# A change to a kernel

A Trainium2 kernel in raw Bass. Each change is traced through the code before it is run; then its result is given, and at the end why.

## The inputs

From the reference program:

~~~python
kernel_name = 'mk_adaln_ffn_d1_seqx_r2_1dd338'
~~~

The reference program's inputs, by name, type and shape:

~~~text
x: float32 [4, 1024, 512]
cond_512: float32 [4, 256]
L0_cond_W: float32 [1536, 512]
L0_cond_b: float32 [512]
L0_ffn_w1: float32 [2048, 512]
L0_ffn_b1: float32 [2048]
L0_ffn_w2: float32 [512, 2048]
L0_ffn_b2: float32 [512]
~~~

## The kernel

This version passes the check below. Parts that the changes do not touch are left out, as marked.

~~~python
from contextlib import ExitStack
import concourse.bass as bass
from concourse import mybir
ALU = mybir.AluOpType
ACT = mybir.ActivationFunctionType
AX = mybir.AxisListType
F32 = mybir.dt.float32
F32R = mybir.dt.float32r
F16 = mybir.dt.float16
I32 = mybir.dt.int32
I16 = mybir.dt.int16
I8 = mybir.dt.int8
U8 = mybir.dt.uint8
P = 128
TB = 512
EPS = 1e-8
LOWEST = -3.0e38
INT_EDGE = 2.0 ** 31
OFFSET = 1024.0
OFFSET_PAIR = 2.0 ** 73 * (1.0 + 25600.0 / 2 ** 23)
BANKS = 8
CONDB_AT, B1_AT = 64, 128
def adaln_quantized_ffn(nc, x, cond, cond_w, cond_b, w1, b1, w2, b2, out):
    B, S, D = x.shape
    C = cond.shape[1]
    F = w1.shape[0]
    T = B * S
    NB = T // TB
    KD = D // P
    FT = F // P
    TJ = TB // P
    KC = 2 * KD
    CK = C // P
    Q = P // 4
    SLOTS = NB // 2
    FQ = FT // 4
    WC = 4 * D
    HALF = TB // 2
    HB = FT * TB
    assert S == 2 * TB and D == TB and F == WC and NB == 2 * B == 2 * KD and NB % 4 == 0
    R = 32
    CG = P // R
    TQ = TB // R
# ... lines 44 to 51 left out
    end_rows = nc.dram_tensor("end_rows", [3 * D], F32, kind="Internal").ap()
    spill = nc.dram_tensor("hidden_spill", [SLOTS, P, HB], F32, kind="Internal").ap()
    with ExitStack() as ctx:
        def sb(name, shape, dt=F32, stack=ctx):
            return stack.enter_context(nc.sbuf_tensor(name, shape, dt))
        def sem(name):
            return ctx.enter_context(nc.semaphore(name))
# ... lines 59 to 97 left out
        with ExitStack() as first:
# ... lines 99 to 102 left out
            cw_lo = sb("cw_lo", [P, KD, D], F32R, first)
        hidden = sb("hidden", [P, SLOTS * HB])
        raw = hidden[:, 2 * HB:4 * HB]
        x_t = raw[:, (NB - 1) * KD * TB:NB * KD * TB].rearrange("p (k t) -> p k t", k=KD)
        cw_in = pool_r[:, 0:KD * D].rearrange("p (k o) -> p k o", k=KD)
# ... lines 108 to 118 left out
        FG, HK = FT // 2, KD // 2
        quarters = pool_q[:, :].bitcast(F16).rearrange("p (s f k q) -> p s f k q", s=4, f=FG, k=HK)
        W11, W12, W21, W22 = (w1_t[:, f * FG:(f + 1) * FG, k * HK:(k + 1) * HK, :] for f in range(2) for k in range(2))
        WS = [quarters[:, i] for i in range(4)]
        def x_quarters(m):
            halves = act_q[:, m * KD * TB:(m + 2) * KD * TB].rearrange("p (n h c) -> p n h c", n=2, h=2)
            return halves[:, 0, 0], halves[:, 1, 0], halves[:, 0, 1], halves[:, 1, 1]
        QT = HK * TB
        steps_h = steps[:, :, :, :].rearrange("p a b t -> p (a b t)")
        XS = [[act_q[:, 3 * KD * TB:3 * KD * TB + QT]] + [steps_h[:, i * QT:(i + 1) * QT] for i in range(1, 4)],
              [act_q[:, i * QT:(i + 1) * QT] for i in range(4)],
              [act_q[:, (4 + i) * QT:(5 + i) * QT] for i in range(4)]]
        PAIRS = [(2, 2, 3), (4, 0, 1), (6, 2, 3)]
        last_tiles_at = [(n, ft) for f in (2, 1) for ft in (FG - f, FT - f) for n in (NB - 2, NB - 1)]
        GROUPS = FG * len(PAIRS) - 2
# ... lines 134 to 140 left out
        bias_parts = steps[:, 0, 0:2, :].bitcast(F32).rearrange("p a b -> p (a b)")
        off2_b = bias_parts
        w_rows = [w_in[:, c % 2, :] for c in range(NB - 1)] + [x_in[:, 0, :]]
        w_hs = [w_h[c % 2] for c in range(NB - 1)] + [x_in[:, 1, WC // 2:WC].bitcast(F16)]
        bank = [ctx.enter_context(nc.psum_tensor(f"bank{i}", [P, 512], F32)) for i in range(BANKS)]
        XT = bank[0:4]
        REL = bank[4:8]
        R1, R2, R5 = (bank[0], bank[3], bank[6]), (bank[1], bank[4]), (bank[2], bank[5], bank[7])
        x0_landed = [sem(f"x0_landed{j}") for j in range(TJ)]
        x_landed = [sem("x_landed0"), sem("x_landed1")]
        cw_landed = [sem(f"cw_landed{k}") for k in range(KD)]
        rest_landed = sem("rest_landed")
        rows_landed = sem("rows_landed")
        b2_landed = sem("b2_landed")
        w_landed = [sem("w_landed0"), sem("w_landed1")]
        last_w_landed = sem("last_w_landed")
        zeroed = sem("zeroed")
        ident_ready = sem("ident_ready")
        dve_step = sem("dve_step")
        cols_turned = sem("cols_turned")
        cw_hi_ready = sem("cw_hi_ready")
        cw_lo_ready = sem("cw_lo_ready")
        x_turned = sem("x_turned")
        hi_ready = sem("hi_ready")
        lo_ready = sem("lo_ready")
        rel_done = sem("rel_done")
        rel_taken = sem("rel_taken")
        winv_ready = sem("winv_ready")
        sw_ready = sem("sw_ready")
        w_steps_ready = sem("w_steps_ready")
        w_h_ready = sem("w_h_ready")
        w_turned = [sem("w_turned0"), sem("w_turned1")]
        cols_taken = sem("cols_taken")
        cond_taken = sem("cond_taken")
        mean_ready = sem("mean_ready")
        bias_done = sem("bias_done")
        parts_ready = sem("parts_ready")
        top_ready = sem("top_ready")
        top_spread = sem("top_spread")
        last_peaked = sem("last_peaked")
        last_taken = sem("last_taken")
        s_in_known = sem("s_in_known")
        s_in_ready = sem("s_in_ready")
        qb_ready = sem("qb_ready")
        first_act_ready = sem("first_act_ready")
        s_h_ready = sem("s_h_ready")
        act_filled = sem("act_filled")
        hid_filled = sem("hid_filled")
        consts_ready = sem("consts_ready")
        w2s_ready = sem("w2s_ready")
        hs_ready = sem("hs_ready")
        fold_done = sem("fold_done")
        fold_taken = sem("fold_taken")
        scaled = sem("scaled")
        y_biased = sem("y_biased")
        y_scaled = sem("y_scaled")
        summed = sem("summed")
        act_q_ready = sem("act_q_ready")
        ends_ready = sem("ends_ready")
        ends_out = sem("ends_out")
        ends_landed = sem("ends_landed")
        ws_ready = sem("ws_ready")
        xs_ready = sem("xs_ready")
        pool_step = sem("pool_step")
        p_done = {i: sem(f"p{i}_done") for i in (1, 2, 3, 4, 5, 6, 7)}
        p1_kept = sem("p1_kept")
        p5_kept = sem("p5_kept")
        x_kept = sem("x_kept")
        c11_taken = sem("c11_taken")
        c12_taken = sem("c12_taken")
        c21_taken = sem("c21_taken")
        c22_taken = sem("c22_taken")
        h_done = sem("h_done")
        h_taken = sem("h_taken")
        spilled = [sem("spilled0"), sem("spilled1")]
        reloaded = [sem("reloaded0"), sem("reloaded1")]
        xres_landed = [sem("xres_landed0"), sem("xres_landed1")]
        s_quant_ready = sem("s_quant_ready")
        first_hid_ready = sem("first_hid_ready")
        hid_ready = sem("hid_ready")
        y_done = sem("y_done")
        y_taken = sem("y_taken")
        stored = [sem("stored0"), sem("stored1")]
        g = GROUPS
        last_banks = [R1[g % 3], R2[g % 2], R5[g % 3], R2[(g - 1) % 2], R1[(g - 2) % 3], R5[(g - 2) % 3], R1[g % 3],
                      R2[g % 2]]
        last_tiles = [(n, ft, to) for (n, ft), to in zip(last_tiles_at, last_banks)]
        last_pieces = [(j, bank[TJ + j], slice(0, D)) for j in range(TJ - 1)]
        last_pieces += [(TJ - 1, bank[BANKS - 1], slice(0, D // 2)), (TJ - 1, bank[0], slice(D // 2, D))]
        FOLDED = (2, 4, 6)
        PLAIN = [n for n in range(NB) if n not in FOLDED]
        SLOT = (0, 1, 2, 3, 1, 2, 3, 1)
        sums_h = hidden[:, 0:HB].bitcast(F16).rearrange("p (w s f c) -> p w s f c", w=2, s=4, f=FG)
        W2S = [sums_h[:, 0, i] for i in range(4)]
        HS = [sums_h[:, 1, i] for i in range(4)]
        B11, B12, B21, B22 = (w2_t[:, f * FG:(f + 1) * FG, c * HALF:(c + 1) * HALF] for f in range(2) for c in range(2))
        def hid_quarters(n):
            return [hid_q[n % 2][:, f * FG:(f + 1) * FG, t * HALF:(t + 1) * HALF] for t in range(2) for f in range(2)]
        out_rows = steps[:, :, :, :].rearrange("p a b t -> p (a b t)").bitcast(F32).rearrange("p (j d) -> p j d", d=D)
        BY_POOL = (0,) + FOLDED
        ROWS = {n: (0, 2, 1, 3) if n in FOLDED else (0, 1, 2, 3) for n in BY_POOL}
        FIRST = slice(0, HALF)
        LAST = slice(HALF, TB)
        F1, F5, F2, FV = (bank[0], bank[3]), bank[1], bank[2], bank[7]
        PRODUCTS = ("1a", "5a", "6a", "3a", "7a", "2a", "1b", "4a", "5b", "6b", "3b", "7b", "2b", "4b")
        TAKES = ("k1a", "k5a", "kxa", "c12a", "m12a", "c22a", "m22a", "c11a", "m11a", "k1b", "c21a", "m21a", "k5b",
                 "kxb", "c12b", "m12b", "c22b", "m22b", "c11b", "m11b", "c21b", "m21b")
        ROW_TAKES = ("m11a", "m21a", "m11b", "m21b")
        def products_to(n, name=None):
            return len(PRODUCTS) * FOLDED.index(n) + (PRODUCTS.index(name) + 1 if name else 0)
        def takes_to(n, name=None):
            return len(TAKES) * FOLDED.index(n) + (TAKES.index(name) + 1 if name else 0)
        HG = FG // 2
        folded_tiles = [h * HG + f + g * FG for h in range(2) for g in range(2) for f in range(HG)]
        ACT_TILES = [list(range(1, FT)), list(range(FG, FT))]
        ACT_TILES += [folded_tiles if n in FOLDED else list(range(FT)) for n in range(2, NB)]
        def tiles_to(n):
            return sum(len(tiles) for tiles in ACT_TILES[:n])
        block = ctx.enter_context(nc.Block())
        @block.sync
        def _(sp):
            def load_x(n, par):
                for c in range(CG):
                    sp.dma_start(x_in[c * R:(c + 1) * R, par, :].rearrange("i (q e) -> i q e", q=TQ),
                                 x_squares[n, c, :, :, :]).then_inc(x_landed[par], 16)
            def load_chunk(c):
                landed = w_landed[c % 2] if c < NB - 1 else last_w_landed
                if c < KD:
                    sp.dma_start(w_rows[c].rearrange("p (j d) -> p j d", j=4), w1_chunks[c]).then_inc(landed, 16)
                else:
                    sp.dma_start(w_rows[c], w2_chunks[c - KD]).then_inc(landed, 16)
            for j in range(TJ):
                sp.dma_start(x_in[:, 0, j * D:(j + 1) * D], x_blocks[0, :, j, :]).then_inc(x0_landed[j], 16)
            for k in range(1, KD):
                sp.dma_start(cw_in[:, k, :], cw_turned[0, :, k, :]).then_inc(cw_landed[k], 16)
            load_x(1, 1)
            for par in range(2):
                sp.sem_inc(spilled[par], 16)
            def turn_w(c):
                sp.wait_ge(w_h_ready, c + 1)
                if c < KD:
                    dst = w1_t[:, 4 * c:4 * c + 4, :, :].rearrange("p f k q -> p (f k) q")
                else:
                    dst = w2_t[:, :, (c - KD) * P:(c - KD + 1) * P]
                sp.dma_start_transpose(dst, w_hs[c]).then_inc(w_turned[c % 2], 16)
            for c in range(2):
                sp.wait_ge(x_turned, KD * (c + 1))
                load_x(c + 2, c)
                load_chunk(c)
            for n in range(1, NB - 1):
                if n + 3 < NB:
                    sp.wait_ge(x_turned, KD * (n + 2))
                    load_x(n + 3, (n + 1) % 2)
                if n == NB - 4:
                    sp.dma_start(cw_rest[:, 0:KD, :], cw_turned[1]).then_inc(rest_landed, 16)
                    sp.dma_start(cw_rest[:, KD:KC, :], cw_rows[:, 2 * KD:3 * KD, :]).then_inc(rest_landed, 16)
                    sp.dma_start(b2_units, b2.rearrange("(c p) -> p c", p=P), allow_slow_non_contiguous=True
                                 ).then_inc(b2_landed, 16)
                if n == NB - 3:
                    sp.wait_ge(x_turned, KD * (n + 2))
                    load_chunk(NB - 1)
                if n < NB - 2:
                    sp.wait_ge(w_steps_ready, 4 * n)
                    load_chunk(n + 1)
                turn_w(n - 1)
            turn_w(NB - 2)
            sp.wait_ge(w_turned[1], 16 * (NB // 2 - 1))
            turn_w(NB - 1)
            def spill_quarter(n, q):
                sp.dma_start(spill[n, :, q * 4 * TB:(q + 1) * 4 * TB],
                             hidden[:, n * HB + q * 4 * TB:n * HB + (q + 1) * 4 * TB]).then_inc(spilled[n % 2], 16)
            for n in range(2):
                for q in range(FQ):
                    sp.wait_ge(h_taken, BANKS + FT * n + 4 * (q + 1))
                    spill_quarter(n, q)
                    if n == 0 and q == 1:
                        sp.wait_ge(ends_ready, 1)
                        sp.dma_start(end_rows.rearrange("(h c p) -> p h c", p=P, h=3), ends[:, :, :],
                                     allow_slow_non_contiguous=True).then_inc(ends_out, 16)
                    if n == 1 and q == 0:
                        sp.wait_ge(ends_out, 16)
                        sp.dma_start(ends_b[:, :], end_rows[0:2 * D].partition_broadcast(P)).then_inc(ends_landed, 16)
                        sp.dma_start(off2_b, end_rows[2 * D:3 * D].partition_broadcast(P)).then_inc(ends_landed, 16)
            for par in range(2):
                sp.wait_ge(spilled[par], 16 + 16 * FQ)
            for half in range(2):
                sp.wait_ge(c11_taken, 4 * (half + 1))
                spill_quarter(2, half)
                sp.wait_ge(c12_taken, 4 * (half + 1))
                spill_quarter(3, half)
                sp.wait_ge(c21_taken, 4 * (half + 1))
                spill_quarter(2, 2 + half)
                sp.wait_ge(c22_taken, 4 * (half + 1))
                spill_quarter(3, 2 + half)
            def load_xres(i):
                sp.dma_start(x_res[:, i * WC:(i + 1) * WC].rearrange("p (j d) -> p j d", d=D), x_blocks[i + SLOTS]
                             ).then_inc(xres_landed[i % 2], 16)
            sp.wait_ge(p_done[4], 2 * FG)
            load_xres(0)
            sp.wait_ge(xres_landed[0], 16)
            load_xres(2)
            sp.wait_ge(h_done, 2 * FT + 8)
            load_xres(1)
            sp.wait_ge(xres_landed[1], 16)
            load_xres(3)
            for par in range(2):
                sp.wait_ge(spilled[par], 16 + 16 * FQ * SLOTS // 2)
            def reload(n):
                if n == SLOTS:
                    sp.wait_ge(first_hid_ready, 2 + FG)
                    sp.wait_ge(hid_ready, tiles_to(2))
                else:
                    sp.wait_ge(hid_ready, tiles_to({5: 3, 6: 4, 7: 5}[n]))
                for q in range(FQ):
                    sp.dma_start(hidden[:, SLOT[n] * HB + q * 4 * TB:SLOT[n] * HB + (q + 1) * 4 * TB],
                                 spill[n - SLOTS, :, q * 4 * TB:(q + 1) * 4 * TB]).then_inc(reloaded[n % 2], 16)
            def store(n):
                slot = n % SLOTS
                if n in BY_POOL:
                    sp.wait_ge(summed, TJ * (BY_POOL.index(n) + 1))
                else:
                    sp.wait_ge(y_taken, TJ * (n // 2 + 1))
                sp.dma_start(out_blocks[(n + SLOTS) % NB],
                             x_res[:, slot * WC:(slot + 1) * WC].rearrange("p (j d) -> p j d", d=D)
                             ).then_inc(stored[n % 2], 16)
            reload(SLOTS)
            for n in range(SLOTS):
                if n > 0:
                    reload(SLOTS + n)
                store(n)
                sp.wait_ge(stored[n % 2], 16 * (n // 2 + 1))
                sp.wait_ge(xres_landed[n % 2], 16 * (SLOTS // 2 + n // 2))
                sp.dma_start(x_res[:, n * WC:(n + 1) * WC].rearrange("p (j d) -> p j d", d=D), x_blocks[n]
                             ).then_inc(xres_landed[n % 2], 16)
            for n in range(SLOTS, NB - 1):
                store(n)
            for i, (j, _, cols) in enumerate(last_pieces):
                sp.wait_ge(y_taken, TJ * (NB // 2 - 1) + i + 1)
                sp.dma_start(out_blocks[SLOTS - 1, :, j, cols],
                             x_res[:, (SLOTS - 1) * WC + j * D + cols.start:(SLOTS - 1) * WC + j * D + cols.stop]
                             ).then_inc(stored[1], 16)
            sp.wait_ge(stored[0], 16 * SLOTS)
            sp.wait_ge(stored[1], 16 * (SLOTS - 1 + len(last_pieces)))
        @block.gpsimd
        def _(pool):
            pool.memset(ident[:, :], 0.0).then_inc(zeroed, 1)
            pool.memset(ident_h[:, :], 0.0).then_inc(zeroed, 1)
            pool.wait_ge(zeroed, 2)
            for m in (ident, ident_h):
                pool.affine_select(out=m[:, :], in_=m[:, :], compare_op=ALU.not_equal, fill=1.0, base=0,
                                   pattern=[[-1, P]], channel_multiplier=1).then_inc(ident_ready, 1)
            def fill(words, i, filled):
                pool.memset(words[:, i * 1024:(i + 1) * 1024], OFFSET_PAIR).then_inc(filled, 1)
            for n in range(1, NB):
                for k in range(KD):
                    pool.wait_ge(hi_ready, KD * n + k + 1)
                    pool.tensor_tensor(x_lo[:, n % 2, k, :], x_t[:, k, :], x_hi[:, n % 2, k, :].bitcast(F32),
                                       ALU.subtract).then_inc(lo_ready, 1)
                if n == 1:
                    fill(pool_r, 0, act_filled)
            pool.wait_ge(bias_done, 1)
            for i in range(2, 6):
                fill(pool_r, i, act_filled)
            pool.wait_ge(w_turned[1], 16 * (NB // 2 - 1))
            fill(pool_r, 1, act_filled)
            pool.wait_ge(qb_ready, 1)
            pool.wait_ge(w_turned[0], 16 * NB // 2)
            pool.wait_ge(w_h_ready, NB)
            for i in range(6, 8):
                fill(pool_r, i, act_filled)
            done = [0]
            def step(ins):
                done[0] += 1
                ins.then_inc(pool_step, 1)
                pool.wait_ge(pool_step, done[0])
            def sum_w(f):
                at = slice(2 * f, 2 * f + 2)
                step(pool.tensor_tensor(WS[0][:, at], W21[:, at], W22[:, at], ALU.add))
                step(pool.tensor_tensor(WS[1][:, at], WS[0][:, at], W11[:, at], ALU.subtract))
                pool.tensor_tensor(WS[2][:, at], W11[:, at], W21[:, at], ALU.subtract).then_inc(ws_ready, 1)
                pool.tensor_tensor(WS[3][:, at], W12[:, at], WS[1][:, at], ALU.subtract).then_inc(ws_ready, 1)
            def sum_x(i):
                x11, x12, x21, x22 = x_quarters(PAIRS[i][0])
                t1, t2, t3, t4 = XS[i]
                step(pool.tensor_tensor(t3, x22, x12, ALU.subtract))
                step(pool.tensor_tensor(t1, x12, x11, ALU.subtract))
                step(pool.tensor_tensor(t2, x22, t1, ALU.subtract))
                pool.tensor_tensor(t4, x21, t2, ALU.subtract).then_inc(xs_ready, 1)
            for par in range(2):
                pool.wait_ge(w_turned[par], 16 * KD // 2)
            pool.wait_ge(w_steps_ready, 4 * (NB - 1))
            pool.wait_ge(act_q_ready, 1)
            sum_w(0)
            sum_w(1)
            pool.wait_ge(act_q_ready, 3)
            pool.wait_ge(first_act_ready, KD + 1)
            sum_x(0)
            sum_w(2)
            sum_w(3)
            pool.wait_ge(act_q_ready, 5)
            pool.wait_ge(h_done, 2 * FT)
            sum_x(1)
            pool.wait_ge(act_q_ready, NB - 1)
            pool.wait_ge(p_done[4], FG)
# ... lines 445 to 453 left out
            for n in BY_POOL:
                pool.wait_ge(xres_landed[n % 2], 16 * (n // 2 + 1))
                for r, j in enumerate(ROWS[n]):
                    xs = x_res[:, n % SLOTS * WC + j * D:n % SLOTS * WC + (j + 1) * D]
                    if n in FOLDED:
                        pool.wait_ge(fold_taken, takes_to(n, ROW_TAKES[r]))
                    else:
                        pool.wait_ge(scaled, r + 1)
                    pool.tensor_tensor(xs, xs, out_rows[:, j, :], ALU.add).then_inc(summed, 1)
        @block.tensor
        def _(pe):
            pe.wait_ge(ident_ready, 2)
            def keep_warm(products, moving, free_bank):
                for _ in range(products):
                    pe.matmul(free_bank[:, 0:moving.shape[-1]], ident_h[:, :], moving, start=True, stop=True)
            def turned_by_pe(j, k):
                return pe.transpose(XT[k][:, j * P:(j + 1) * P],
                                    x_in[:, 0, j * D:(j + 1) * D].rearrange("p (r k) -> p k r", k=KD)[:, k, :],
                                    ident[:, :])
            def product(n, k, ot, w, v):
                return pe.matmul(REL[ot][:, :], w[:, k, ot * P:(ot + 1) * P], v[:, n % 2, k, :],
                                 start=(k == 0 and w is cw_hi and v is x_hi),
                                 stop=(k == KD - 1 and w is cw_lo))
            def relation(n, ot):
                pe.wait_ge(rel_taken, KD * (n - 1) + ot + 1)
                for k in range(KD):
                    if ot == 0:
                        pe.wait_ge(lo_ready, KD * n + k + 1)
                    for w, v in ((cw_hi, x_hi), (cw_hi, x_lo), (cw_lo, x_hi)):
                        mm = product(n, k, ot, w, v)
                mm.then_inc(rel_done, 1)
# ... lines 485 to 528 left out
            for k in range(KC):
                v = bias_in[:, k if k < KD else KD + (k - KD) % CK, :]
                mm = pe.matmul(XT[0][(k % 4) * Q:(k % 4 + 1) * Q, :], v, cw_rest[:, k, :],
                               start=(k < 4), stop=(k >= KC - 4))
# ... lines 533 to 544 left out
            def spread_top():
                pe.matmul(XT[0][:, 0:P], col[:, 0:1].to_broadcast([P, P]), ident[:, :], start=True, stop=True
                          ).then_inc(top_spread, 1)
# ... lines 548 to 555 left out
            def product1(n, ft):
                pe.wait_ge(h_taken, FT * n + ft + 1)
                for k in range(KD):
                    mm = pe.matmul(bank[ft % BANKS][:, :], w1_t[:, ft, k, :],
                                   act_q[:, bass.ds(n * (KD * TB) + k * TB, TB)],
                                   start=(k == 0), stop=(k == KD - 1))
                mm.then_inc(h_done, 1)
# ... lines 563 to 580 left out
            def part(i, G, w, v, to, start=False):
                for k in range(HK):
                    mm = pe.matmul(to[:, :], w[:, G % FG, k, :], v[:, k * TB:(k + 1) * TB],
                                   start=(start and k == 0), stop=(k == HK - 1),
                                   skip_group_check=not start)
                mm.then_inc(p_done[i], 1)
            def old_tile(b):
                return BANKS + FT + BANKS + b + 1
            def part1(G):
                x11, _, x21, _ = x_quarters(PAIRS[G // FG][0])
                if G % FG == 0:
                    pe.wait_ge(act_q_ready, 2 * (G // FG) + 3)
                if G < 3:
                    pe.wait_ge(h_taken, old_tile(3 * G))
                else:
                    pe.wait_ge(c21_taken, G - 2)
                part(1, G, W11, x11, R1[G % 3], start=True)
            def part2(G):
                _, _, x21, _ = x_quarters(PAIRS[G // FG][0])
                if G < 2:
                    pe.wait_ge(h_taken, old_tile(3 * G + 1))
                else:
                    pe.wait_ge(c11_taken, G - 1)
                part(2, G, W12, x21, R2[G % 2], start=True)
            def part5(G):
                pe.wait_ge(xs_ready, G // FG + 1)
                if G < FG and G % 2 == 0:
                    pe.wait_ge(ws_ready, G + 2)
                if G < 3:
                    pe.wait_ge(h_taken, old_tile((2, 5, 7)[G]))
                else:
                    pe.wait_ge(c12_taken, G - 2)
                part(5, G, WS[0], XS[G // FG][0], R5[G % 3], start=True)
            def part6(G):
                pe.wait_ge(p1_kept, G + 1)
                part(6, G, WS[1], XS[G // FG][1], R1[G % 3])
            def part7(G):
                pe.wait_ge(x_kept, G + 1)
                part(7, G, WS[2], XS[G // FG][2], R1[G % 3])
            def part3(G):
                pe.wait_ge(p5_kept, G + 1)
                part(3, G, WS[3], x_quarters(PAIRS[G // FG][0])[3], R5[G % 3])
            def part4(G):
                pe.wait_ge(c22_taken, G + 1)
                part(4, G, W22, XS[G // FG][3], R1[G % 3])
# ... lines 626 to 636 left out
            def plain_tile(n, ft, to):
                for k in range(KD):
                    mm = pe.matmul(to[:, :], w1_t[:, ft, k, :], act_q[:, (n * KD + k) * TB:(n * KD + k + 1) * TB],
                                   start=(k == 0), stop=(k == KD - 1))
                mm.then_inc(h_done, 1)
# ... lines 642 to 669 left out
            def product2(n, j, ft, y_bank, cols):
                return pe.matmul(y_bank[:, cols], hid_q[n % 2][:, ft, j * P:(j + 1) * P], w2_t[:, ft, cols],
                                 start=(ft == 0), stop=(ft == FT - 1))
            def folded(n):
                a11, a12, a21, a22 = hid_quarters(n)
                sums = 8 * FOLDED.index(n)
                def part2(i, a, b, to, start=False):
                    for f in range(FG):
                        mm = pe.matmul(to[:, 0:HALF], a[:, f, i * P:(i + 1) * P], b[:, f, :],
                                       start=(start and f == 0), stop=(f == FG - 1), skip_group_check=not start)
                    mm.then_inc(fold_done, 1)
                if n == FOLDED[0]:
                    pe.wait_ge(scaled, TJ)
                    pe.wait_ge(w2s_ready, 4)
                else:
                    pe.wait_ge(fold_taken, takes_to(n))
                pe.wait_ge(hid_ready, tiles_to(n + 1))
                part2(0, a11, B11, F1[0], start=True)
                pe.wait_ge(hs_ready, sums + 5)
# ... lines 689 to 714 left out
            for ft in range(FT):
                if ft > 0:
                    pe.wait_ge(hid_ready, ft)
                for j in range(TJ):
                    if ft == 0 and j % 2 == 0:
                        pe.wait_ge(first_hid_ready, j // 2 + 1)
                    mm = product2(0, j, ft, bank[j], slice(0, D))
                    if ft == FT - 1:
                        mm.then_inc(y_done, 1)
            for n in range(1, NB - 1):
# ... lines 725 to 727 left out
                for j in range(TJ):
# ... lines 729 to 734 left out
                    for ft in range(FT):
                        if j == 0 and n == 1 and ft < FG:
                            pe.wait_ge(first_hid_ready, 2 + ft + 1)
                        elif j == 0:
                            pe.wait_ge(hid_ready, tiles_to(n) + ACT_TILES[n].index(ft) + 1)
                        mm = product2(n, j, ft, bank[TJ + j % 3], slice(0, D))
                    mm.then_inc(y_done, 1)
            n = NB - 1
            pe.wait_ge(hid_ready, tiles_to(NB))
            for i, (j, y_bank, cols) in enumerate(last_pieces):
                if i == 0:
# ... lines 746 to 752 left out
        def _(act):
            def take_hi(n, k):
                act.wait_ge(x_turned, KD * n + k + 1)
                act.activation(x_hi[:, n % 2, k, :], XT[k][:, :] if n == 0 else x_t[:, k, :],
                               ACT.Copy, accum_out=xsum[:, n * KD + k:n * KD + k + 1]).then_inc(hi_ready, 1)
            def round_w(c):
                act.wait_ge(winv_ready, c + 1)
                act.wait_ge(w_h_ready, c)
                for j in range(4):
                    t = 0 if c >= KD else j
                    act.activation(w_steps[:, j * D:(j + 1) * D], w_rows[c][:, j * D:(j + 1) * D], ACT.Copy,
                                   scale=winv[:, c % 2 + c // (NB - 1), t:t + 1]).then_inc(w_steps_ready, 1)
            def cast_w(c):
                act.wait_ge(w_steps_ready, 4 * (c + 1))
                if c == NB - 1:
                    act.wait_ge(x_turned, KD * NB)
                elif c >= 2:
                    act.wait_ge(w_turned[c % 2], 16 * (c // 2))
                if c >= KD:
                    act.activation(w_hs[c], w_steps, ACT.Copy, accum_out=w2_sum[:, c - KD:c - KD + 1]
                                   ).then_inc(w_h_ready, 1)
                    return
                for j in range(4):
                    ins = act.activation(w_hs[c][:, j * D:(j + 1) * D], w_steps[:, j * D:(j + 1) * D], ACT.Copy,
                                         accum_out=w1_sum[:, 4 * c + j:4 * c + j + 1])
                ins.then_inc(w_h_ready, 1)
            act.dma_start(cw_in[:, 0, :], cw_turned[0, :, 0, :]).then_inc(cw_landed[0], 16)
            act.dma_start(cond_rows, cond.rearrange("b (k p) -> b k p", p=P)).then_inc(rows_landed, 16)
            act.dma_start(condb_rows, cond_b.rearrange("(k p) -> k p", p=P)).then_inc(rows_landed, 16)
            act.dma_start(b1_rows, b1.rearrange("(k p) -> k p", p=P)).then_inc(rows_landed, 16)
            for k in range(KD):
                act.wait_ge(cw_landed[k], 16)
                act.activation(cw_hi[:, k, :], cw_in[:, k, :], ACT.Copy).then_inc(cw_hi_ready, 1)
                take_hi(0, k)
            for n in range(NB - 1):
                for k in range(KD):
                    take_hi(n + 1, k)
                if n > 0:
                    round_w(n - 1)
                    cast_w(n - 1)
            round_w(NB - 2)
            cast_w(NB - 2)
            round_w(NB - 1)
            act.wait_ge(last_peaked, 1)
            act.activation(raw[:, (NB * KD - 1) * TB:NB * KD * TB], REL[KD - 1][:, :], ACT.Copy).then_inc(last_taken, 1)
            act.wait_ge(last_taken, 1)
            cast_w(NB - 1)
            act.wait_ge(s_in_ready, 1)
            def round_act(n):
                act.wait_ge(act_filled, (1, 6, 2, 3, 4, 5, 7, 8)[n])
                for k in range(KD):
                    at = slice((n * KD + k) * TB, (n * KD + k + 1) * TB)
                    ins = act.activation(act_low[:, at], raw[:, at], ACT.Identity, scale=s_in_inv[:, 0:1],
                                         bias=bias1_inv[:, k, n // 2:n // 2 + 1])
                ins.then_inc(act_q_ready, 1)
            for n in range(1, NB):
                round_act(n)
            def hidden_tile(slot, ft):
                return hidden[:, slot * HB + ft * TB:slot * HB + (ft + 1) * TB]
            def keep1(G):
                act.wait_ge(p_done[1], G + 1)
                act.activation(hidden_tile(PAIRS[G // FG][1], G % FG), R1[G % 3][:, :], ACT.Identity,
                               bias=qb1[:, G % FG:G % FG + 1]).then_inc(p1_kept, 1)
            def keep_x(G):
                act.wait_ge(p_done[6], G + 1)
                act.activation(hidden_tile(PAIRS[G // FG][2], G % FG), R1[G % 3][:, :], ACT.Identity,
                               bias=qb1[:, G % FG:G % FG + 1]).then_inc(x_kept, 1)
            def keep5(G):
                act.wait_ge(p_done[5], G + 1)
                act.activation(hidden_tile(PAIRS[G // FG][2], FG + G % FG), R5[G % 3][:, :], ACT.Identity,
                               bias=qb1[:, FG + G % FG:FG + G % FG + 1]).then_inc(p5_kept, 1)
            act.wait_ge(act_q_ready, NB - 1)
            act.wait_ge(qb_ready, 1)
            for G in range(GROUPS + 1):
                if G % FG == 0 and G > 0:
                    for par in range(2):
                        act.wait_ge(spilled[par], 16 + 16 * FQ * (G // FG))
                if G >= 1:
                    keep_x(G - 1)
                if G < GROUPS:
                    keep1(G)
                    keep5(G)
            act.wait_ge(s_h_ready, 1)
            act.activation(s_quant[:, :], s1[:, :], ACT.Copy, scale=s_h_inv[:, 0:1]).then_inc(s_quant_ready, 1)
            act.wait_ge(s_quant_ready, 1)
            for n in range(NB):
                if n < 2:
                    act.wait_ge(hid_filled, 4 * (n + 1))
                elif n - 2 in FOLDED:
                    act.wait_ge(fold_done, products_to(n - 2, PRODUCTS[-1]))
                else:
                    act.wait_ge(y_done, TJ * (PLAIN.index(n - 2) + 1))
                if n >= SLOTS:
                    act.wait_ge(reloaded[n % 2], 16 * FQ * ((n - SLOTS) // 2 + 1))
                for ft in ACT_TILES[n]:
                    act.activation(hid_low[n % 2][:, ft, :],
                                   hidden[:, SLOT[n] * HB + ft * TB:SLOT[n] * HB + (ft + 1) * TB],
                                   ACT.Copy, scale=s_quant[:, ft:ft + 1]).then_inc(hid_ready, 1)
        @block.vector
        def _(dve):
            done = [0]
            def step(ins):
                done[0] += 1
                ins.then_inc(dve_step, 1)
                dve.wait_ge(dve_step, done[0])
            def mark(ins):
                done[0] += 1
                ins.then_inc(dve_step, 1)
                return done[0]
            def take_lo(n, k):
                dve.wait_ge(hi_ready, KD * n + k + 1)
                dve.tensor_tensor(x_lo[:, n, k, :], XT[k][:, :], x_hi[:, n, k, :].bitcast(F32),
                                  ALU.subtract).then_inc(lo_ready, 1)
            def turn_x(n):
                dve.wait_ge(x_landed[n % 2], 16 * CG * ((n + 1) // 2))
                if n > 1:
                    dve.wait_ge(rel_done, KD * (n - 1))
                squares = x_in[:, n % 2, :].rearrange("p (q r k) -> p k q r", q=TQ, k=KD)
                for k in range(KD):
                    if n > 1:
                        dve.wait_ge(lo_ready, KD * (n - 1) + k + 1)
                    dve.transpose(x_t[:, k, :].rearrange("p (q i) -> p q i", i=R),
                                  squares[:, k, :, :]).then_inc(x_turned, 1)
            def take_relation(n, ot):
                dve.wait_ge(rel_done, KD * n + ot + 1)
                dve.tensor_scalar(raw[:, (n * KD + ot) * TB:(n * KD + ot + 1) * TB], REL[ot][:, :], 1.0, None,
                                  ALU.mult, ALU.max, accum_out=raw_max[:, n * KD + ot:n * KD + ot + 1]
                                  ).then_inc(rel_taken, 1)
            def scale_w(n):
                w2_rows = n >= KD
                cols = 1 if w2_rows else 4
                par = n % 2
                if n == NB - 1:
                    dve.wait_ge(last_w_landed, 16)
                else:
                    dve.wait_ge(w_landed[par], 16 * (n // 2 + 1))
                step(dve.tensor_reduce(wmax[:, par, 0:cols], w_rows[n].rearrange("p (j d) -> p j d", j=cols),
                                       AX.X, ALU.max, apply_absolute_value=True))
                step(dve.tensor_scalar(wmax[:, par, 0:cols], wmax[:, par, 0:cols], EPS, 1.0 / 127.0,
                                       ALU.max, ALU.mult))
                dve.tensor_copy(sw2[:, n - KD:n - KD + 1] if w2_rows else sw1[:, 4 * n:4 * n + 4],
                                wmax[:, par, 0:cols]).then_inc(sw_ready, 1)
                dve.reciprocal(winv[:, par + n // (NB - 1), 0:cols], wmax[:, par, 0:cols]).then_inc(winv_ready, 1)
            step(dve.memset(hmax[:, :], LOWEST))
            step(dve.memset(raw_max[:, :], LOWEST))
            def take_columns():
                dve.wait_ge(cols_turned, 1)
                turned = REL[KD - 1]
                dve.tensor_copy(cond_cols[:, :], turned[:, 0:CK * B]).then_inc(cond_taken, 1)
                dve.tensor_copy(condb_col[:, :], turned[:, CONDB_AT:CONDB_AT + KD])
                dve.tensor_copy(b1_col[:, :], turned[:, B1_AT:B1_AT + FT]).then_inc(cols_taken, 1)
            dve.wait_ge(ident_ready, 1)
            step(dve.tensor_reduce(fold[:, :], ident[:, :].rearrange("p (g q) -> p q g", q=Q)[:, 0:B, :],
                                   AX.X, ALU.add))
            for k in range(KD):
                dve.wait_ge(cw_landed[k], 16)
                dve.wait_ge(cw_hi_ready, k + 1)
                dve.tensor_tensor(cw_lo[:, k, :], cw_in[:, k, :], cw_hi[:, k, :].bitcast(F32), ALU.subtract
                                  ).then_inc(cw_lo_ready, 1)
                if k == 0:
                    take_columns()
                take_lo(0, k)
            step(dve.memset(rows[:, 0:(KD + CK) * Q], 0.0))
            dve.wait_ge(cond_taken, 1)
            step(dve.tensor_copy(bias_in[:, KD:KD + CK, 0:B], cond_cols[:, :].rearrange("p (k b) -> p k b", k=CK)))
            turn_x(1)
            for ot in range(KD):
                take_relation(0, ot)
            for n in range(1, NB - 1):
                turn_x(n + 1)
                take_relation(n, 0)
                if n == NB - 2:
                    halves = xsum[:, :].rearrange("p (b h k) -> p h k b", h=2, k=KD)
                    dve.wait_ge(hi_ready, NB * KD)
# ... lines 927 to 958 left out
            def scale_of(count, scale, inverse, ready):
                dve.wait_ge(top_spread, count)
                all_tops = XT[0][:, 0:P]
                step(dve.tensor_scalar(all_tops, all_tops, 1.0 / 255.0, EPS / 255.0, ALU.mult, ALU.max,
                                       accum_out=scale[:, :]))
                dve.reciprocal(inverse[:, :], scale[:, :]).then_inc(ready, 1)
                dve.wait_ge(ready, 1)
# ... lines 966 to 981 left out
            def rounded(value, as_int, kept):
                step(dve.tensor_copy(as_int, value))
                step(dve.tensor_scalar(kept, value, -INT_EDGE, INT_EDGE, ALU.max, ALU.min))
                step(dve.tensor_tensor(value, value, kept, ALU.subtract))
                step(dve.tensor_tensor(value, value, as_int, ALU.add))
# ... lines 987 to 994 left out
            def take_tile(at, y_bank, ft, taken):
                dve.tensor_scalar(hidden[:, at:at + TB], y_bank[:, :], qb1[:, ft:ft + 1], hmax[:, ft:ft + 1],
                                  ALU.add, ALU.max, accum_out=hmax[:, ft:ft + 1]).then_inc(taken, 1)
            def take_h(n):
                dve.wait_ge(h_taken, BANKS + FT * n)
                for ft in range(FT):
                    if n == 0 and ft == FT // 4:
                        dve.wait_ge(w_turned[1], 16 * NB // 2)
                    if n == 0 and ft == FT // 2:
                        dve.wait_ge(w_h_ready, NB)
                        dve.tensor_scalar(off2, w2_sum[:, :], -OFFSET, None, ALU.mult).then_inc(ends_ready, 1)
                    dve.wait_ge(h_done, FT * n + ft + 1)
                    take_tile(n * HB + ft * TB, bank[ft % BANKS], ft, h_taken)
            take_h(0)
            take_h(1)
            def add_tile(slot, ft, y_bank, taken):
                tile = hidden[:, slot * HB + ft * TB:slot * HB + (ft + 1) * TB]
                dve.tensor_tensor_reduce(tile, tile, y_bank[:, :], 1.0, hmax[:, ft:ft + 1], ALU.add, ALU.max,
                                         accum_out=hmax[:, ft:ft + 1]).then_inc(taken, 1)
            def take11(G):
                dve.wait_ge(p_done[2], G + 1)
                dve.wait_ge(p1_kept, G + 1)
                add_tile(PAIRS[G // FG][1], G % FG, R2[G % 2], c11_taken)
            def take12(G):
                dve.wait_ge(p_done[3], G + 1)
                dve.wait_ge(x_kept, G + 1)
                add_tile(PAIRS[G // FG][2], G % FG, R5[G % 3], c12_taken)
            def take22(G):
                dve.wait_ge(p_done[7], G + 1)
                dve.wait_ge(p5_kept, G + 1)
                add_tile(PAIRS[G // FG][2], FG + G % FG, R1[G % 3], c22_taken)
            def take21(G):
                dve.wait_ge(p_done[4], G + 1)
                take_tile(PAIRS[G // FG][1] * HB + (FG + G % FG) * TB, R1[G % 3], FG + G % FG, c21_taken)
            dve.wait_ge(h_taken, BANKS + 2 * FT)
            dve.wait_ge(act_q_ready, NB - 1)
            for G in range(GROUPS):
                if G % FG == 2 and G > FG:
                    for par in range(2):
                        dve.wait_ge(spilled[par], 16 + 16 * FQ * (G // FG))
                if G >= 2:
                    dve.wait_ge(c11_taken, G - 1)
# ... lines 1037 to 1049 left out
            for i, (n, ft, y_bank) in enumerate(last_tiles):
# ... lines 1051 to 1061 left out
                if i % 2 == 1:
                    dve.wait_ge(h_taken, BANKS + 2 * FT + i)
                take_tile((n - SLOTS) * HB + ft * TB, y_bank, ft, h_taken)
            dve.wait_ge(h_taken, BANKS + 2 * FT + 8)
            dve.wait_ge(c12_taken, GROUPS)
# ... lines 1067 to 1072 left out
            for cols in (slice(0, HALF), slice(HALF, TB)):
                dve.tensor_scalar(hid_low[0][:, 0, cols], hidden[:, cols], s1[:, 0:1], s_h_inv[:, 0:1],
                                  ALU.mult, ALU.mult).then_inc(first_hid_ready, 1)
            dve.wait_ge(ends_landed, 32)
            step(dve.tensor_scalar(s2_b, s2_b, s_h[:, 0:1], None, ALU.mult))
# ... lines 1078 to 1082 left out
            for ft in range(FG):
                dve.tensor_scalar(hid_low[1][:, ft, :], hidden[:, HB + ft * TB:HB + (ft + 1) * TB],
                                  s1[:, ft:ft + 1], s_h_inv[:, 0:1], ALU.mult, ALU.mult).then_inc(first_hid_ready, 1)
            dve.wait_ge(first_hid_ready, 2)
            dve.wait_ge(hid_ready, tiles_to(1))
            dve.tensor_tensor(W2S[0], B12, B11, ALU.subtract).then_inc(w2s_ready, 1)
            dve.wait_ge(w2s_ready, 1)
# ... lines 1090 to 1093 left out
            def finish0(j):
                y = bank[j][:, :]
                dve.wait_ge(y_done, j + 1)
                step(dve.tensor_tensor(y, y, b2_b, ALU.add))
                dve.tensor_tensor(out_rows[:, j, :], y, s2_b, ALU.mult).then_inc(scaled, 1)
            def add_bias(n, j):
                y = bank[TJ + j % 3][:, :]
                dve.wait_ge(y_done, TJ * PLAIN.index(n) + j + 1)
                dve.tensor_tensor(y, y, b2_b, ALU.add).then_inc(y_biased, 1)
            def scale_y(n, j):
                y = bank[TJ + j % 3][:, :]
                dve.wait_ge(y_biased, TJ * (n // 2) + j + 1)
                dve.tensor_tensor(y, y, s2_b, ALU.mult).then_inc(y_scaled, 1)
            def add_x(n, j):
                xs = x_res[:, n % SLOTS * WC + j * D:n % SLOTS * WC + (j + 1) * D]
                dve.wait_ge(xres_landed[1], 16 * (n // 2 + 1))
                dve.wait_ge(y_scaled, TJ * (n // 2) + j + 1)
                dve.tensor_tensor(xs, xs, bank[TJ + j % 3][:, :], ALU.add).then_inc(y_taken, 1)
            def finish(n, j):
                add_bias(n, j)
                scale_y(n, j)
                add_x(n, j)
            def sum_hidden(n, h):
# ... lines 1117 to 1119 left out
                count = 8 * FOLDED.index(n) + 4 * h
                dve.wait_ge(hid_ready, tiles_to(n) + FG * (h + 1))
                dve.wait_ge(fold_done, products_to(n))
                dve.tensor_tensor(t1, a21, a22, ALU.subtract).then_inc(hs_ready, 1)
# ... lines 1124 to 1128 left out
            def finish_folded(n):
                two = n == FOLDED[0]
                def keep(product, row, cols, r):
                    dve.wait_ge(fold_done, products_to(n, product))
                    dve.tensor_tensor(out_rows[:, row, cols], r[:, FIRST], b2_b[:, cols], ALU.add
                                      ).then_inc(fold_taken, 1)
                def result(name, product, row, cols, r, to, kept=None):
                    dve.wait_ge(fold_done, products_to(n, product))
                    if kept:
                        dve.wait_ge(fold_taken, takes_to(n, kept))
                    dve.tensor_tensor(to[:, FIRST], out_rows[:, row, cols] if kept else b2_b[:, cols], r[:, FIRST],
                                      ALU.add).then_inc(fold_taken, 1)
                    dve.wait_ge(fold_taken, takes_to(n, name))
                    dve.tensor_tensor(out_rows[:, row, cols], to[:, FIRST], s2_b[:, cols], ALU.mult
                                      ).then_inc(fold_taken, 1)
# ... lines 1144 to 1148 left out
                if two:
                    scale_y(n - 1, 2)
                else:
                    add_bias(n - 1, 3)
                keep("6a", 0, LAST, F1[0])
# ... lines 1154 to 1159 left out
                if two:
                    add_bias(n - 1, 3)
                else:
                    scale_y(n - 1, 3)
                result("c21a", "4a", 2, FIRST, F1[0], F1[0])
                keep("5b", 3, LAST, F5)
                if two:
                    scale_y(n - 1, 3)
                else:
                    add_x(n - 1, 3)
                keep("6b", 1, LAST, F1[1])
# ... lines 1171 to 1178 left out
            for n in range(1, NB - 1, 2):
# ... lines 1180 to 1183 left out
                sum_hidden(n + 1, 1)
                finish(n, 1 if n == 1 else 2)
                finish_folded(n + 1)
            dve.wait_ge(xres_landed[1], 16 * SLOTS)
            for i, (j, y_bank, cols) in enumerate(last_pieces):
                y = y_bank[:, cols]
                xs = x_res[:, (SLOTS - 1) * WC + j * D + cols.start:(SLOTS - 1) * WC + j * D + cols.stop]
                dve.wait_ge(y_done, TJ * (len(PLAIN) - 1) + i + 1)
                step(dve.tensor_tensor(y, y, b2_b[:, cols], ALU.add))
# ... lines 1193 to 1195 left out
_INS = ['x', 'cond_512', 'L0_cond_W', 'L0_cond_b', 'L0_ffn_w1', 'L0_ffn_b1', 'L0_ffn_w2', 'L0_ffn_b2']
def kernel(**inputs):
# ... lines 1198 to 1203 left out
    for name in _INS:
        a = _np.ascontiguousarray(inputs[name])
        arrays[f"in_{name}_dram"] = a
        args.append(nc.dram_tensor(f"in_{name}_dram", a.shape, _mybir.dt.from_np(a.dtype), kind="ExternalInput").ap())
    shape = inputs['x'].shape
    args.append(nc.dram_tensor("out_dram", shape, _mybir.dt.float32, kind="ExternalOutput").ap())
# ... lines 1210 to 1213 left out
~~~

## The check

Each version is built for the chip and then run in the instruction-level simulator with its race detector on. The run must end, and the outputs must be finite and agree with the reference within bounds. A version can fail by a data race, a semaphore race, a deadlock, NaN or inf, wrong values, a read of memory that it has not written, or a refusal by the build. The simulator fills memory that was never written with NaN and refuses most reads of bytes that still belong to an earlier tile. The race detector takes semaphore waits and drains, with what follows from them, as order. Queue order serves between TensorE's matmuls and transposes, except in the row-tile case below; on another engine it does not order a compute instruction's write after an earlier compute instruction's read, whatever the distance. It also counts as data races, when nothing orders them, two engines on one PSUM bank and 32-partition quadrant, reads included; two matmuls from different row tiles of one tiling mode into one bank and quadrant; and two Pool instructions in which different Q7 cores both read or both write the same 16 partitions, the cores being counted from each operand's start partition. A wait on an engine's compute instruction covers its earlier compute instructions. Most reads of SBUF or PSUM bytes last written under another tensor's name are refused, padding included.

## Change 1, to the kernel above

~~~diff
--- before.py
+++ after.py
@@ -345,15 +345,6 @@
             load_xres(3)
             for par in range(2):
                 sp.wait_ge(spilled[par], 16 + 16 * FQ * SLOTS // 2)
-            def reload(n):
-                if n == SLOTS:
-                    sp.wait_ge(first_hid_ready, 2 + FG)
-                    sp.wait_ge(hid_ready, tiles_to(2))
-                else:
-                    sp.wait_ge(hid_ready, tiles_to({5: 3, 6: 4, 7: 5}[n]))
-                for q in range(FQ):
-                    sp.dma_start(hidden[:, SLOT[n] * HB + q * 4 * TB:SLOT[n] * HB + (q + 1) * 4 * TB],
-                                 spill[n - SLOTS, :, q * 4 * TB:(q + 1) * 4 * TB]).then_inc(reloaded[n % 2], 16)
             def store(n):
                 slot = n % SLOTS
                 if n in BY_POOL:
@@ -363,10 +354,7 @@
                 sp.dma_start(out_blocks[(n + SLOTS) % NB],
                              x_res[:, slot * WC:(slot + 1) * WC].rearrange("p (j d) -> p j d", d=D)
                              ).then_inc(stored[n % 2], 16)
-            reload(SLOTS)
             for n in range(SLOTS):
-                if n > 0:
-                    reload(SLOTS + n)
                 store(n)
                 sp.wait_ge(stored[n % 2], 16 * (n // 2 + 1))
                 sp.wait_ge(xres_landed[n % 2], 16 * (SLOTS // 2 + n // 2))
@@ -835,6 +823,13 @@
             act.wait_ge(s_h_ready, 1)
             act.activation(s_quant[:, :], s1[:, :], ACT.Copy, scale=s_h_inv[:, 0:1]).then_inc(s_quant_ready, 1)
             act.wait_ge(s_quant_ready, 1)
+            def reload(n):
+                if n == SLOTS:
+                    act.wait_ge(first_hid_ready, 2 + FG)
+                act.wait_ge(hid_ready, tiles_to(n - SLOTS + 2))
+                for q in range(FQ):
+                    act.dma_start(hidden[:, SLOT[n] * HB + q * 4 * TB:SLOT[n] * HB + (q + 1) * 4 * TB],
+                                  spill[n - SLOTS, :, q * 4 * TB:(q + 1) * 4 * TB]).then_inc(reloaded[n % 2], 16)
             for n in range(NB):
                 if n < 2:
                     act.wait_ge(hid_filled, 4 * (n + 1))
@@ -848,6 +843,8 @@
                     act.activation(hid_low[n % 2][:, ft, :],
                                    hidden[:, SLOT[n] * HB + ft * TB:SLOT[n] * HB + (ft + 1) * TB],
                                    ACT.Copy, scale=s_quant[:, ft:ft + 1]).then_inc(hid_ready, 1)
+                if 0 < n <= SLOTS:
+                    reload(n - 1 + SLOTS)
         @block.vector
         def _(dve):
             done = [0]
~~~

### Trace

1. The diff, hunk by hunk.
   - Hunk 1 deletes `def reload(n)` from the SP block: waits on `first_hid_ready` and `hid_ready`, and four DMAs from `spill` into a slot of `hidden`, each adding 16 to `reloaded[n % 2]`.
   - Hunk 2 deletes the SP calls `reload(SLOTS)` and `reload(SLOTS + n)` in the store loop.
   - Hunk 3 defines `reload` in the ACT block with the same DMAs, and the wait index `tiles_to(n - SLOTS + 2)`.
   - Hunk 4 calls `reload(n - 1 + SLOTS)` after ACT's tiles of n = 1 to 4.

2. Numbers. D = TB = 512, so KD = 4, NB = 8, SLOTS = 4, WC = F = 2048, FT = 16, FG = 8, FQ = 4, HB = 8192 and GROUPS = 22. `ACT_TILES` has 15, 8, then 16 entries each. So `tiles_to(1..5)` is 15, 23, 39, 55, 71.

3. Are the new indices the old ones? n = 4 gives `tiles_to(2)` = 23; n = 5, 6, 7 give `tiles_to(3)`, `(4)`, `(5)` = 39, 55, 71, which matches the deleted `{5: 3, 6: 4, 7: 5}`. The calls run at n = 1, 2, 3, 4 and issue reloads 4, 5, 6, 7, each once. Same thresholds, same destinations.

4. Is each destination slot free? `SLOT = (0, 1, 2, 3, 1, 2, 3, 1)`.
   - Reload 4 writes slot 1. Its readers are ACT's tiles of n = 1 (`ft` 8 to 15) and DVE's `hidden[:, HB + ft * TB:...]` for `ft` 0 to 7. The waits `first_hid_ready >= 10` and `hid_ready >= 23` cover both.
   - Reload 5 writes slot 2 after 39, reload 6 slot 3 after 55: all 16 ACT reads of those slots have completed.
   - Reload 7 writes slot 1 again after 71, when the tiles of n = 4 have been read; those reads had waited for reload 4.
   ACT being the issuer gives no completion order for its own reads by itself, but the explicit `act.wait_ge(hid_ready, ...)` does. The write-after-read question closes for every slot.

5. Does the move lose the order after the spill writes in DRAM? SP's `sp.wait_ge(spilled[par], 16 + 16 * FQ * SLOTS // 2)` stays on SP, at 16 + 128 = 144, and reload no longer follows it. ACT has its own wait: in `for G in range(GROUPS + 1)`, at G = 8 and G = 16, `act.wait_ge(spilled[par], 16 + 16 * FQ * (G // FG))`. G = 16 gives 16 + 64 * 2 = 144, for both parities. The total on each is 16 from `sem_inc`, 64 from slot 0 or 1 and 64 from slot 2 or 3, which is 144. So ACT has seen every spill land, and this also orders the spill DMAs' reads of `hidden` before the reloads overwrite it. Closed on ACT's own queue.

6. Were other SP waits guarding the reloads? SP previously also passed `p_done[4]`, `h_done` and `xres_landed` waits. Earlier users of slots 1 to 3 include DVE's takes, ACT's keeps and the last tiles. ACT's `s_h_ready` wait follows the final maximum over the hidden values, which DVE reaches after its takes. ACT's scaled reads of each slot depend on those writes already, and reload follows those reads. `x_res` is a separate live buffer by name; its placement is in lines left out.

7. Can ACT block itself? Reload 4 waits for ten `first_hid_ready` increments: two for `hid_low[0]`, eight for `hid_low[1]`, all from DVE. Before the last eight, DVE waits for `ends_landed >= 32`, from SP DMAs issued in the early spill loop; lines 1078 to 1082 are left out. The next printed DVE wait on ACT is `hid_ready >= tiles_to(1)`, 15, already supplied. PE's product 0 needs two first-tile increments and 15 from ACT, also supplied, so ACT's `y_done >= 4` before n = 2 can be met. The `hid_ready` waits in reload concern tiles just issued, so they drain.
   For the consumers: n = 4 waits `reloaded[0] >= 64` (reload 4, issued after n = 1); n = 5 waits `reloaded[1] >= 64` (after n = 2); n = 6 waits 128 on parity 0 (after n = 3); n = 7 waits 128 on parity 1 (after n = 4). Every issue precedes its wait in the ACT stream. No cycle appears.

8. Can reload 6 meet the wait meant for reload 4? Reload 6 adds to `reloaded[0]` and is issued after n = 3, before ACT's wait for 64 at n = 4. The Trainium skill warns that two DMAs in flight on one semaphore can fill each other's count. In the code before the change, reload 6 waited for `hid_ready >= 55`, and `store(1)` for `y_taken >= 4`; neither printed wait needs ACT's wait at n = 4. Likewise reload 7 waited for 71, which precedes ACT's wait at n = 5. So the same overlap of issue and wait existed on SP's queue, and that version passes; this limits the suspicion without proving it away.
   Timing on ACT: reload 4 moves 4 MiB, about 12 µs at the HBM rate. Between its issue and reload 6 lie 32 activations of 512 columns, around 20 µs, plus PE waits for products 0 and 1. Reloads 5 and 7 are separated by n = 3 and n = 4 in the same way. All increments still come from one queue in one issue order. The earlier batch should have landed first; a strict semaphore check remains the residual risk.

9. What does SP lose? `store(n)` keeps its `summed` or `y_taken` wait, and the following x load keeps `stored` and `xres_landed`. Neither reads `hidden`, so the removed `hid_ready` waits protected nothing there. SP's stores now start no later than before.

10. Legality. The DMA is fp32 to fp32 without cast, between DRAM and SBUF, on 128 partitions, issued from ACT, an HWDGE issuer by the Trainium skill; ACT already issues `act.dma_start`. `SLOT`, `HB`, `spill` and `tiles_to` are defined before the block. No storage is added.

11. Weighing. The riskiest new access is reload's read of `spill` from a queue without SP's spill wait, closed by ACT's G = 16 wait at 144. The shared `reloaded` parity is the remaining doubt, similar in kind to the passing version. The forecast is a pass.

Verdict before the run: it passes the check (chance of passing: 84 in 100).

### Result

The version failed with a semaphore race.

~~~text
SemaphoreRace: Activation (I-2879) waits for semaphore $183 reloaded0 >= 64, which can be met by Activation (I-2829) (incremented it to 16), Activation (I-2830) (incremented it to 32), Activation (I-2831) (incremented it to 48), Activation (I-2832) (incremented it to 64) and also by Activation (I-2873) (incremented it to 80), Activation (I-2874) (incremented it to 96), Activation (I-2875) (incremented it to 112), Activation (I-2876) (incremented it to 128): on hardware the wait may pass after either.
~~~

## Trying a fix

Step 8 found it: I-2829 to I-2832 are reload 4, I-2873 to I-2876 reload 6, and I-2879 is n = 4's wait for 64. Nothing orders reload 6's increments after either; reload 7 repeats this on `reloaded[1]`. Each second reload must wait for its parity's first.

~~~diff
--- before.py
+++ after.py
@@ -828,4 +828,6 @@
                     act.wait_ge(first_hid_ready, 2 + FG)
                 act.wait_ge(hid_ready, tiles_to(n - SLOTS + 2))
+                if n >= SLOTS + 2:
+                    act.wait_ge(reloaded[n % 2], 16 * FQ)
                 for q in range(FQ):
                     act.dma_start(hidden[:, SLOT[n] * HB + q * 4 * TB:SLOT[n] * HB + (q + 1) * 4 * TB],
~~~

Reloads 6 and 7 are issued only after 64 has arrived on their parity, so their increments follow the counted ones, and the later wait for 64 is safe. The added waits need only reloads 4 and 5, already issued on ACT, so no cycle appears. Final counts stay at 128 and no storage is added. The remaining risk is a second fault after the reported wait; the slot and spill waits appear to exclude one. Chance of passing: 91 in 100.

The patched version passed the check.

The pass confirms that the added waits remove this race and that no second fault appears in the simulator; the patched version was not run on a chip. The patch cures the fault, and keeps the change. It gives up issuing reload 6 while reload 4 is in flight, and reload 7 while reload 5 is. "Each second reload must wait" is too strong: a separate semaphore for each reload, with ACT's waits moved to them, would remove the race without that wait.

## Why change 1 failed

By the check's semaphore rule, a later increment is safe when ordered after the wait, or after the increments it counts. Before the change, SP's `stored` waits between the reloads very likely supplied the second order: each followed a store issued after the earlier reload. The Trainium skill's DMA page says two in-flight DMAs sharing a semaphore can fill each other's count, so a chip may be exposed; whether these batches would overlap there was not tested.

The trace in hindsight. Step 8 found the pair and then dismissed it. It said "the same overlap of issue and wait existed on SP's queue" after checking `y_taken >= 4` and `hid_ready >= 55`, but passed over the next wait in the SP loop, `sp.wait_ge(stored[n % 2], 16 * (n // 2 + 1))`. Listing everything SP waited for between its reload calls would have shown a separation that ACT lacks.

Step 8 then relied on a 20 µs estimate and on one queue's issue order, although the DMA page it drew on says that the completions of separate engines can mix. Step 9 listed `stored` only as protection for the x load and missed its likely second use. Step 11 repeated the error when it called the doubt "similar in kind to the passing version". Steps 3 and 5 recount correctly.

To carry over. When DMAs that share a semaphore move to another issuing queue, list every wait the old queue made between the batches, including waits on unrelated later DMAs. If a wait counts the first batch alone and the new queue has nothing that proves that batch landed before the second is issued, make it wait for the first batch, or give each batch its own semaphore.
